# A change to a kernel

A Trainium2 kernel in raw Bass. Each change is traced through the code before it is run; then its result is given, and at the end why.

## The inputs

From the reference program:

~~~python
kernel_name = 'mk_cond_seq_d2_seqx_r4_9d95fd'
~~~

The reference program's inputs, by name, type and shape:

~~~text
x: float32 [8, 512, 256]
cond_1024: float32 [8, 256]
mask_BxS_bf1: bool [8, 512]
mask_BxS_bk0: bool [8, 512]
L0_cond_torus_dist: float32 [1, 512, 512]
L0_cond_ln1_g: float32 [256]
L0_cond_ln1_b: float32 [256]
L0_cond_Wqkv: float32 [256, 768]
L0_cond_Wout: float32 [256, 256]
L0_cond_torus_scale: float32 [16]
L0_cond_ln2_g: float32 [256]
L0_cond_ln2_b: float32 [256]
L0_cond_W1: float32 [256, 1024]
L0_cond_b1: float32 [1024]
L0_cond_W2: float32 [1024, 256]
L0_cond_b2: float32 [256]
L0_cond_Wt: float32 [256, 512]
L0_cond_bt: float32 [512]
L1_cond_qkv_w: float32 [256, 768]
L1_cond_proj_w: float32 [256, 256]
L1_cond_proj_b: float32 [256]
L1_cond_fc1_w: float32 [256, 1024]
L1_cond_fc1_b: float32 [1024]
L1_cond_fc2_w: float32 [1024, 256]
L1_cond_fc2_b: float32 [256]
L1_cond_ada1_w: float32 [256, 256]
L1_cond_ada1_b: float32 [256]
L1_cond_ada2_w: float32 [256, 1536]
L1_cond_ada2_b: float32 [1536]
~~~

## The kernel

This version passes the check below. Parts that the changes do not touch are left out, as marked.

~~~python
from contextlib import ExitStack
import concourse.bass as bass
from concourse import mybir
ALU = mybir.AluOpType
ACT = mybir.ActivationFunctionType
F32 = mybir.dt.float32
F32R = mybir.dt.float32r
U8 = mybir.dt.uint8
I32 = mybir.dt.int32
# ... lines 10 to 16 stand in the diff
    F = d["L0_cond_W1"].shape[1]
    HD = D // H
    TT = L // P
    DC = D // P
    FCH = F // P
    HG = 4
    G = H // HG
    SLOT = P // HG
    KROWS = 4 * HD
    UNITS = 2 * H
    HALF = L // 2
    GQ = 2 * G
    TILES = 2 * UNITS
# ... lines 30 to 43 left out
    STEPS = UNITS + 5
# ... lines 45 to 60 left out
    for order in ORDER:
        passed = [(p, 0) for p in order if kind(p) == 1]
        for turn in range(B):
            passed += [(p, turn + kind(p)) for p in order if 0 <= turn + kind(p) < B]
        passed += [(p, B - 1) for p in order if kind(p) == -1]
        PLACE.append({x: n for n, x in enumerate(passed)})
    def place(blk, piece, b):
        if isinstance(b, int):
            return PLACE[blk][piece, b]
        return PLACE[blk][piece, 2] - 2 * ND + b * ND
    for blk in range(2):
        for p in ORDER[blk]:
            for turn in range(1, B - 1):
                b = turn + kind(p)
# ... lines 75 to 78 left out
    with ExitStack() as ctx:
        def sb(name, shape, dt=F32):
            return ctx.enter_context(nc.sbuf_tensor(name, shape, dt))
        def sem(name):
            return ctx.enter_context(nc.semaphore(name))
# ... lines 84 to 89 left out
        score_bank = [ctx.enter_context(nc.psum_tensor(f"score{i}", [P, L], F32)) for i in range(2)]
        turned_bank = [ctx.enter_context(nc.psum_tensor(f"turned{i}", [P, L], F32)) for i in range(2)]
        pv_bank = ctx.enter_context(nc.psum_tensor("pv", [P, L], F32))
        token_bank = ctx.enter_context(nc.psum_tensor("token", [P, L], F32))
        dense_bank = [ctx.enter_context(nc.psum_tensor(f"dense{i}", [P, L], F32)) for i in range(2)]
        w_qkv = sb("w_qkv", [P, 2, DC, 3 * D], F32R)
        w_out = sb("w_out", [P, 2, DC, D], F32R)
        w_up = sb("w_up", [P, 2, DC, F], F32R)
        w_down = sb("w_down", [P, FCH, D])
        up_bias = sb("up_bias", [P, FCH])
        down_bias = sb("down_bias", [P, D])
# ... lines 101 to 107 stand in the diff
        ab = sb("ab", [P, 2, DC, B])
        x_in_t = sb("x_in_t", [P, TT, D])
        x_res = sb("x_res", [P, TT, D])
        x_norm = sb("x_norm", [P, TT, D])
        branch = dist[:, 0:2, :].rearrange("p a (c n) -> p (a c) n", n=D)
        mod = dist[:, 2:4, :].rearrange("p a (c n) -> p (a c) n", n=D)
        feat_a = sb("feat_a", [P, 2, DC, L], F32R)
        feat_m = sb("feat_m", [P, 2, DC, L], F32R)
        qk_high = sb("qk_high", [P, 4, L], F32R)
        qk_low = sb("qk_low", [P, 4, L], F32R)
        q_rows = sb("q_rows", [KROWS + 1, 2, HG, L], F32R)
        k_rows = sb("k_rows", [KROWS + 1, 2, HG, L], F32R)
        v_ext = sb("v_ext", [P, TT, H, SLOT])
        bias = sb("bias", [P, 2, 2, L])
        shifted = sb("shifted", [P, 3, 2, L])
        probs = sb("probs", [P, RING, TT, HALF])
        head_out = sb("head_out", [P, 2, HALF])
        inv_sum = sb("inv_sum", [P, 2, HG])
# ... lines 126 to 132 stand in the diff
        rstd = sb("rstd", [P, 2, TT])
        mask_row = sb("mask_row", [KROWS + 1, L], U8)
        mask_neg = sb("mask_neg", [KROWS + 1, L], F32R)
        mask_col = sb("mask_col", [P, TT], U8)
        mask_colf = sb("mask_colf", [P, TT])
        early_max = sb("early_max", [1, B])
        early_flag = sb("early_flag", [1, B], I32)
        cond_t = sb("cond_t", [P, DC, B])
        cond_g = sb("cond_g", [P, DC, B])
# ... lines 142 to 150 left out
        early = shifted[0:B, 0:2, :, :].rearrange("p a b c -> p (a b c)")
        ada2_bias = early[:, 0:1536]
        ada = bias[0:B, :, :, :].rearrange("p a b c -> p (a b c)")[:, 0:1536]
# ... lines 154 to 175 left out
        S = []
        for blk in range(2):
            n = {"blk": blk}
            for name in ("x_loaded", "res_loaded", "mask_loaded", "mask_ready", "col_loaded", "col_ready",
                         "vmask_ready", "mod_loaded", "halves_stored0", "halves_stored1", "base_free",
                         "group0_loaded", "group1_loaded", "group_used", "scores_ready", "scores_used",
                         "bias_ready", "bias_used", "shifted_ready", "turned_ready", "probs_ready", "probs_used",
                         "head_out_ready", "token_ready", "inv_ready", "attn_ready", "dense_ready",
                         "dense_used0", "dense_used1", "t1_high", "t2_high", "t3_high", "qk_high", "t1_low", "t2_low",
                         "stats_ready0", "stats_ready1",
                         "mean_ready0", "mean_ready1", "var_ready0", "var_ready1", "rstd_ready0", "rstd_ready1",
                         "norm_ready0", "norm_ready1", "mid_ready", "res_ready0", "res_ready1", "scaled",
# ... lines 188 to 190 left out
        def after(eng, s, b, per_batch, n):
            eng.wait_ge(s, b * per_batch + n)
        def after_alone(eng, s, b, per_batch, n):
            eng.wait_ge(s, b * per_batch + n)
            eng.sem_inc(carried, 1)
        def used(s, piece):
            return (s["dense_used0"], s["dense_used1"])[bank_of(s["blk"], piece)]
        def count_in_bank(s, piece, b):
            n = PLACE[s["blk"]]
            if isinstance(b, int):
# ... lines 201 to 214 left out
        def run(eng, blk, prologue, turn, epilogue):
            prologue()
            by_mask(eng, blk, 0, turn, False, True)
            with eng.Fori(1, B - 1) as b:
                by_mask(eng, blk, b, turn, True, True)
            by_mask(eng, blk, B - 1, turn, True, False)
            epilogue()
        def by_mask(eng, blk, b, turn, *has):
            if blk == 0:
                turn(b, *has, False)
                return
            flag = eng.value_load(flags[0:1, bass.ds(b, 1)], min_val=0, max_val=1)
            with eng.If(flag > 0):
                turn(b, *has, False)
            with eng.Else():
                turn(b, *has, True)
        def pieces(blk, k, b, has_back, has_front):
            for p in AT_STEP[blk].get(k, []):
                if {-1: has_back, 0: True, 1: has_front}[kind(p)]:
# ... lines 234 to 237 left out
        def _(sp):
            def load_small(dst, src):
                sp.dma_start(dst, src).then_inc(small_loaded, 16)
# ... lines 241 to 243 left out
            def load_weights(blk, pre, up_b, down, down_b):
                for dst, src in ((w_down[:, :, :], d[pre + down].rearrange("(c p) n -> p c n", p=P)),
                                 (up_bias[:, :], d[pre + up_b].rearrange("(c p) -> p c", p=P)),
                                 (down_bias[:, :], d[pre + down_b].unsqueeze(0).broadcast_to([P, D])),
                                 (out_bias[:, :], d["L1_cond_proj_b"].unsqueeze(0).broadcast_to([P, D]))):
                    sp.dma_start(dst, src).then_inc(w_loaded[blk], 16)
            with nc.allow_non_contiguous_dma(reason="small vectors laid on partitions"):
                load_small(cond_t[:, 0, :], d["cond_1024"][:, 0:P].rearrange("b p -> p b"))
                load_small(cond_t[:, 1, :], d["cond_1024"][:, P:D].rearrange("b p -> p b"))
                load_small(w_t, d["L0_cond_Wt"].rearrange("(c p) n -> p c n", p=P))
                load_small(bt_col[:, :], d["L0_cond_bt"].rearrange("(c p) -> p c", p=P))
                load_small(ln1_gb[:, 0, :], d["L0_cond_ln1_g"].rearrange("(c p) -> p c", p=P))
                load_small(ln1_gb[:, 1, :], d["L0_cond_ln1_b"].rearrange("(c p) -> p c", p=P))
                load_small(ln2_gb[:, 0, :], d["L0_cond_ln2_g"].rearrange("(c p) -> p c", p=P))
                load_small(ln2_gb[:, 1, :], d["L0_cond_ln2_b"].rearrange("(c p) -> p c", p=P))
                load_small(ada1, d["L1_cond_ada1_w"].rearrange("(c p) n -> p c n", p=P))
                load_small(ada1_col[:, :], d["L1_cond_ada1_b"].rearrange("(c p) -> p c", p=P))
# ... lines 261 to 267 stand in the diff
                sp.wait_ge(dve_consts, DVE_CONSTS)
                sp.wait_ge(pool_consts, POOL_CONSTS)
                sp.wait_ge(setup_step, SETUP_STEPS)
                sp.dma_start(mod_rows, mod_out).then_inc(mod_stored, 16)
                sp.dma_start(flags, early_flag[:, :]).then_inc(mod_stored, 16)
                sp.wait_ge(mod_stored, 32)
                sp.sem_inc(setup_done, 1)
                for blk, s in enumerate(S):
                    x_src = (d["x"], x_mid)[blk]
                    y_dst = (x_mid, out)[blk]
                    mask = (d["mask_BxS_bf1"], d["mask_BxS_bk0"])[blk]
# ... lines 279 to 284 left out
                    def load_mod(b, s=s):
                        sp.dma_start(mod.rearrange("p a n -> p (a n)"),
                                     mod_rows[b].unsqueeze(0).broadcast_to([P, 4 * D])).then_inc(s["mod_loaded"], 16)
                    def load_mask(b, s=s, mask=mask, blk=blk):
                        sp.dma_start(mask_row[KROWS:KROWS + 1, :], mask[bass.ds(b, 1), :])\
                            .then_inc(s["mask_loaded"], 16)
                        if blk == 1:
                            sp.dma_start(mask_col[:, :], mask[b].rearrange("(t p) -> p t", p=P))\
                                .then_inc(s["col_loaded"], 16)
                    def store_halves(b, s=s, blk=blk):
                        for c in range(4):
# ... lines 296 to 299 left out
                            sp.dma_start(qk_halves[blk, b, 0, c % 2, rows, :], qk_high[:, c, :].bitcast(F32))\
# ... lines 301 to 303 left out
                    def load_group(b, g, s=s, blk=blk):
                        after_alone(sp, (s["halves_stored0"], s["halves_stored1"])[g // 2], b, 64, 64)
                        if g == 2:
                            sp.sem_inc(s["base_free"], 1)
                        after_alone(sp, s["mask_ready"], b, 1, 1)
                        after_alone(sp, s["group_used"], b, G, g + 1)
                        loaded = (s["group0_loaded"], s["group1_loaded"])[g % 2]
                        rows = slice(HG * HD * g, HG * HD * (g + 1))
# ... lines 312 to 318 left out
                        sp.dma_start(k_rows[KROWS:KROWS + 1, g % 2, :, :].bitcast(F32),
                                     mask_neg[KROWS:KROWS + 1, :].bitcast(F32).unsqueeze(1)
                                     .broadcast_to([1, HG, L])).then_inc(loaded, 16)
                    def store_y(b, s=s, y_dst=y_dst):
                        after_alone(sp, s["y_ready"], b, 1, 2)
# ... lines 324 to 331 left out
                    def turn(b, has_back, has_front, short, s=s, blk=blk):
                        if has_back:
                            after_alone(sp, s["y_ready"], b, 1, 0)
                            load_res(b - 1)
                            if blk == 1:
                                load_mod(b - 1)
                        if has_front:
                            if blk == 0:
                                after_alone(sp, s["norm_ready0"], b, 1, 1)
                            load_x(b + 1)
                        load_group(b, 2)
                        load_group(b, 3)
                        if has_front:
                            after_alone(sp, s["group1_loaded"], b, 2 * 9 * 16, 2 * 9 * 16)
                            after_alone(sp, s["group0_loaded"], b, 2 * 9 * 16, 2 * 9 * 16)
                            if blk == 1:
                                after_alone(sp, s["vmask_ready"], b, 1, 1)
                            load_mask(b + 1)
                            store_halves(b + 1)
                            load_group(b + 1, 0)
                        if has_back:
                            store_y(b - 1)
                        if has_front:
                            load_group(b + 1, 1)
# ... lines 356 to 367 left out
                    run(sp, 0, prologue, turn, epilogue)
        @block.gpsimd
        def _(pool):
            pool.memset(ident[:, :], 0.0).then_inc(pool_consts, 1)
            pool.memset(minus_half[:, :], -0.5).then_inc(pool_consts, 1)
            pool.wait_ge(pool_consts, 1)
            pool.affine_select(out=ident[:, :], in_=ident[:, :], compare_op=ALU.not_equal, fill=1.0, base=0,
                               pattern=[[-1, P]], channel_multiplier=1).then_inc(pool_consts, 1)
            pool.wait_ge(setup_done, 1)
            for blk, s in enumerate(S):
                def inverse_std(b, n, s=s):
                    after_alone(pool, s[f"mean_ready{n}"], b, 1, 1)
                    pool.tensor_scalar_add(var_eps[:, n, :], mean_var[:, n, :, 1], EPS).then_inc(s[f"var_ready{n}"], 1)
                    after(pool, s[f"var_ready{n}"], b, 1, 1)
# ... lines 382 to 390 stand in the diff
                    after_alone(pool, s["probs_used"], b, GQ, 1)
                    after_alone(pool, s["col_loaded"], b, 16, 16)
                    pool.tensor_copy(mask_colf[:, :], mask_col[:, :]).then_inc(s["col_ready"], 1)
                    after_alone(pool, s["col_ready"], b, 1, 1)
# ... lines 395 to 401 stand in the diff
                    after_alone(pool, s["res_ready1"], b, 1, 1)
                def add_shift(b, n, s=s):
                    if n == 0:
                        after(pool, s["res_loaded"], b, 16, 16)
                        after(pool, s["mod_loaded"], b, 16, 16)
                    else:
                        piece_ready(pool, s, ("t2", DC - 1), b)
                    pool.tensor_tensor(x_res[:, :, :], x_res[:, :, :],
                                       mod[:, 2 * n + 1:2 * n + 2, :].broadcast_to([P, TT, D]), ALU.add)\
                        .then_inc(s[f"res_ready{n}"], 1)
                    after_alone(pool, s[f"res_ready{n}"], b, 1, 1)
                def back(b, has_front, blk=blk):
                    if blk == 0:
                        inverse_std(b, 1)
                        add_bias(b)
                    else:
                        add_shift(b, 0)
                        inverse_std(b, 0)
                        add_shift(b, 1)
                    if has_front:
                        mask(b + 2)
                    if blk == 1:
                        inverse_std(b, 1)
                def prologue(blk=blk):
# ... lines 426 to 436 stand in the diff
                        mask(b + 1)
                run(pool, 0, prologue, turn, lambda: back(B - 1, False))
        @block.tensor
        def _(pe):
            pe.wait_ge(small_loaded, 16 * SMALL_LOADS)
            pe.wait_ge(cond_ready, 1)
            for c in range(4):
                for k in range(DC):
                    mm = pe.matmul(dense_bank[0][:, B * c:B * c + B], w_t[:, k, P * c:P * c + P], cond_g[:, k, :],
# ... lines 446 to 453 left out
            for c in range(3):
                bank = (score_bank[0], score_bank[1], turned_bank[0])[c]
# ... lines 456 to 465 left out
            for blk, s in enumerate(S):
# ... lines 467 to 486 left out
                def dense(piece, b, s=s, blk=blk):
# ... lines 488 to 504 left out
                    elif name == "t2":
                        after(pe, s["norm_ready1" if blk == 0 else "mid_ready"], b, 1, 1)
# ... lines 507 to 529 left out
                def scores(b, u, short, s=s):
                    g, half, j = u // 8, u // 4 % 2, u % 4
# ... lines 532 to 534 left out
                    if short:
                        after(pe, s["scores_used"], b, TILES, max(2 * u, 2))
                        for i in range(2):
                            q0 = HALF * half + P * i
                            mm = pe.matmul(score_bank[u % 2][:, HALF * i:HALF * i + HALF],
                                           q_rows[:, g % 2, j, q0:q0 + P], k_rows[:, g % 2, j, L - HALF:L],
                                           start=True, stop=True)
                        mm.then_inc(s["scores_ready"], 2)
                        return
                    for i in range(2):
                        t = 2 * u + i
                        after(pe, s["scores_used"], b, TILES, t + 1)
                        q0 = HALF * half + P * i
                        pe.matmul(score_bank[t % 2][:, :], q_rows[:, g % 2, j, q0:q0 + P],
                                  k_rows[:, g % 2, j, :], start=True, stop=True).then_inc(s["scores_ready"], 1)
                def release_group(b, g, s=s):
                    after(pe, s["scores_ready"], b, TILES, 16 * (g + 1))
                    pe.sem_inc(s["group_used"], 1)
                def turn_unit(b, u, short, s=s):
                    if short:
                        after(pe, s["scores_used"], b, TILES, 2 * u + 2 + 2)
                        after(pe, s["probs_ready"], b, TILES, max(2 * u, 2))
                        for i in range(2):
                            mm = pe.transpose(turned_bank[u % 2][:, P * i:P * i + P], shifted[:, u % 3, i, 0:P],
# ... lines 559 to 561 left out
                    after(pe, s["shifted_ready"], b, UNITS, u + 1)
                    for pair in range(2):
                        z = 2 * u + pair
                        after(pe, s["probs_ready"], b, TILES, z + 1)
                        for kk in range(2):
                            kt = 2 * pair + kk
                            for i in range(2):
                                mm = pe.transpose(turned_bank[z % 2][:, HALF * kk + P * i:HALF * kk + P * i + P],
                                                  shifted[:, u % 3, i, P * kt:P * kt + P], ident[:, :])
                        mm.then_inc(s["turned_ready"], 1)
                def attend(b, gq, key_tiles, short, s=s, blk=blk):
                    if gq == 0:
                        for t in [TT - 1] if short else key_tiles:
# ... lines 575 to 577 left out
                    if key_tiles[0] == 0:
                        after(pe, s["probs_ready"], b, TILES, 8 * gq + 8 + 2)
                        after(pe, s["head_out_ready"], b, GQ, gq + 1)
                    for kt in key_tiles if not short else [TT - 1]:
                        for j in range(HG):
                            mm = pe.matmul(pv_bank[SLOT * j:SLOT * j + SLOT, 0:HALF],
                                           v_ext[:, kt, HG * (gq // 2) + j, :],
                                           probs[:, (4 * gq + j) % RING, kt, :], start=(kt == 0 or short), stop=(kt == TT - 1),
# ... lines 586 to 595 left out
                def turn(b, has_back, has_front, short, blk=blk):
                    for k in range(STEPS):
                        if k < UNITS:
                            scores(b, k, short)
                        if k >= 10 and (k - 10) % 8 == 0:
                            release_group(b, (k - 10) // 8)
                        for first, last, lag in ATTEND:
                            if k >= lag and (k - lag) % 4 == 0 and (k - lag) // 4 < GQ:
                                if not short:
                                    attend(b, (k - lag) // 4, range(first, last), False)
                                elif last == TT:
                                    attend(b, (k - lag) // 4, range(TT), True)
                        if TURN <= k < TURN + UNITS:
                            turn_unit(b, k - TURN, short)
                        if k >= OUT + 2 and (k - OUT - 2) % 4 == 0:
                            to_tokens(b, (k - OUT - 2) // 4)
                        for piece, of in pieces(blk, k, b, has_back, has_front):
                            dense(piece, of)
                        if has_back and k in DOWN_STEP[blk]:
                            down_chunks(b - 1, *DOWN_STEP[blk][k])
                    for gq in range(GQ):
                        if OUT + 2 + 4 * gq >= STEPS:
                            to_tokens(b, gq)
# ... lines 619 to 627 left out
                run(pe, blk, prologue, turn, epilogue)
        @block.scalar
        def _(act):
            def high_weights(blk):
                act.wait_ge(raw_loaded[blk], 16 * RAW_LOADS)
                for wide, raw_w in ((w_qkv, raw_qkv), (w_out, raw_out), (w_up, raw_up)):
                    act.activation(wide[:, 0, :, :], raw_w, ACT.Copy).then_inc(w_high[blk], 1)
# ... lines 635 to 637 left out
            for c in range(DC):
                act.activation(u_t[:, c, :], dense_bank[1][:, B * c:B * c + B], ACT.Silu,
                               bias=ada1_col[:, c:c + 1]).then_inc(silu_ready, 1)
# ... lines 641 to 643 left out
            for blk, s in enumerate(S):
                if blk == 1:
                    act.wait_ge(w_loaded[blk], 16 * W_LOADS)
                def dense(piece, b, s=s, blk=blk):
                    name, i = piece
                    bank = dense_bank[bank_of(blk, piece)]
                    if name in ("t1", "t2", "t3"):
                        piece_ready(act, s, piece, b)
                        high = (feat_a if name == "t1" else feat_m)[:, 0, i, :]
                        if blk == 0 and name != "t3":
                            factor, offset = ((ab[:, x, i, bass.ds(b, 1)] if name == "t1" else ln2_gb[:, x, i:i + 1])
                                              for x in range(2))
                            act.activation(feat_tmp[:, i, :], bank[:, :], ACT.Identity, scale=factor, bias=offset)\
                                .then_inc(used(s, piece), 1)
                            piece_read(act, s, piece, b)
                            act.activation(high, feat_tmp[:, i, :], ACT.Copy).then_inc(s[name + "_high"], 1)
                        else:
                            act.activation(high, bank[:, :], ACT.Copy).then_inc(s[name + "_high"], 1)
                    elif name == "qk":
                        piece_ready(act, s, piece, b)
# ... lines 664 to 670 stand in the diff
                                after(act, s["col_ready"], b, 1, 1)
                            after(act, s["probs_used"], b, GQ, 1)
                        piece_ready(act, s, piece, b)
                        act.activation(v_ext[:, i, :, 0:HD], bank[:, 0:D].rearrange("p (h e) -> p h e", h=H),
                                       ACT.Copy, scale=1.0 if blk == 0 else mask_colf[:, i:i + 1])\
                            .then_inc(used(s, piece), 1)
                    elif name == "up":
# ... lines 678 to 689 stand in the diff
                    elif u >= RING and (u - RING) % HG == 0:
                        after(act, s["probs_used"], b, GQ, 1 + (u - RING) // HG + 1)
                    if short:
                        after(act, s["turned_ready"], b, TILES, 2 * u + 2)
                        act.activation(probs[:, u % RING, TT - 1, :], turned_bank[u % 2][:, 0:HALF], ACT.Exp)\
                            .then_inc(s["probs_ready"], 2)
                        return
                    for pair in range(2):
                        z = 2 * u + pair
                        after(act, s["turned_ready"], b, TILES, z + 1)
                        act.activation(probs[:, u % RING, 2 * pair:2 * pair + 2, :],
                                       turned_bank[z % 2][:, :].rearrange("p (a c) -> p a c", a=2), ACT.Exp)\
                            .then_inc(s["probs_ready"], 1)
                def take_out(b, gq, s=s):
                    after(act, s["probs_used"], b, GQ, gq + 1 + 1)
                    after(act, s["attn_ready"], b, GQ, gq + 1)
# ... lines 706 to 721 stand in the diff
                        if OUT + 4 * gq >= STEPS:
                            take_out(b, gq)
                def prologue(blk=blk):
                    for piece in ORDER[blk]:
                        if kind(piece) == 1:
                            dense(piece, 0)
                def epilogue(blk=blk):
                    for piece in ORDER[blk]:
                        if kind(piece) == -1:
# ... lines 731 to 733 left out
                run(act, blk, prologue, turn, epilogue)
        @block.vector
        def _(dve):
            steps = 0
            def step(ins):
                nonlocal steps
                steps += 1
                ins.then_inc(setup_step, 1)
                dve.wait_ge(setup_step, steps)
# ... lines 743 to 745 left out
                    dve.tensor_tensor(wide[:, 1, :, :], raw_w, wide[:, 0, :, :].bitcast(F32), ALU.subtract)\
                        .then_inc(w_split[blk], 1)
            dve.memset(no_bias[:, :], 0.0).then_inc(dve_consts, 1)
            step(dve.memset(v_ext[:, :, :, :], 0.0))
            dve.memset(v_ext[:, :, :, HD], 1.0).then_inc(dve_consts, 1)
            dve.memset(q_rows[KROWS:KROWS + 1, :, :, :].bitcast(F32), 1.0).then_inc(dve_consts, 1)
            for s in S:
                for name, n in (("base_free", 1), ("group_used", 2), ("scores_used", 2), ("bias_used", 2),
                                ("probs_ready", 2), ("probs_used", 1), ("head_out_ready", 1), ("attn_ready", 2),
# ... lines 755 to 761 stand in the diff
            step(dve.tensor_scalar_add(tp[:, 0:2, :], tp[:, 0:2, :], 1.0))
            step(dve.tensor_tensor(ab[:, 0, :, :], tp[:, 0:2, :],
                                   ln1_gb[:, 0, :].unsqueeze(2).broadcast_to([P, DC, B]), ALU.mult))
            step(dve.tensor_tensor(ab[:, 1, :, :], tp[:, 0:2, :],
                                   ln1_gb[:, 1, :].unsqueeze(2).broadcast_to([P, DC, B]), ALU.mult))
            step(dve.tensor_tensor(ab[:, 1, :, :], ab[:, 1, :, :], tp[:, 2:4, :], ALU.add))
            low_weights(0)
            for c in range(3):
                dve.wait_ge(ada_ready, c + 1)
                bank = (score_bank[0], score_bank[1], turned_bank[0])[c]
                step(dve.tensor_tensor(ada[:, L * c:L * c + L], bank[0:B, :], ada2_bias[:, L * c:L * c + L], ALU.add))
            for n in range(2):
                shift, scale, gate = (ada[:, (3 * n + m) * D:(3 * n + m + 1) * D] for m in range(3))
                step(dve.scalar_tensor_tensor(out=mod_out[:, 2 * n * D:(2 * n + 1) * D], in0=scale, scalar=1.0,
                                              in1=gate, op0=ALU.add, op1=ALU.mult))
                step(dve.tensor_tensor(mod_out[:, (2 * n + 1) * D:(2 * n + 2) * D], shift, gate, ALU.mult))
            step(dve.tensor_reduce(early_max[:, :], all_masks[:, :, 0:EARLY], mybir.AxisListType.X, ALU.max))
            step(dve.tensor_copy(early_flag[:, :], early_max[:, :]))
            assert steps == SETUP_STEPS
            dve.wait_ge(setup_done, 1)
            for blk, s in enumerate(S):
                def norm_stats(b, n, src, s=s):
                    for t in range(TT):
                        ins = dve.bn_stats(stats[:, n, t, :], src[:, t, :])
                    ins.then_inc(s[f"stats_ready{n}"], 1)
                    after_alone(dve, s[f"stats_ready{n}"], b, 1, 1)
                    for t in range(TT):
                        ins = dve.bn_aggr(mean_var[:, n, t, :], stats[:, n, t, :])
                    ins.then_inc(s[f"mean_ready{n}"], 1)
                def norm_apply(b, n, src, s=s):
                    after(dve, s[f"rstd_ready{n}"], b, 1, 1)
                    for t in range(TT):
                        ins = dve.tensor_scalar(x_norm[:, t, :], src[:, t, :], mean_var[:, n, t, 0:1],
                                                rstd[:, n, t:t + 1], ALU.subtract, ALU.mult)
                    ins.then_inc(s[f"norm_ready{n}"], 1)
                def modulate(b, n, out_t, done, s=s):
                    after(dve, s[f"norm_ready{n}"], b, 1, 1)
                    dve.tensor_tensor(x_norm[:, :, :], x_norm[:, :, :],
                                      mod[:, 2 * n:2 * n + 1, :].broadcast_to([P, TT, D]), ALU.mult)\
# ... lines 801 to 803 left out
                    dve.tensor_tensor(out_t, x_norm[:, :, :], x_res[:, :, :], ALU.add).then_inc(s[done], 1)
                def norm(what, n, b, s=s, blk=blk):
                    if blk == 0 and n == 0:
# ... lines 807 to 809 left out
                        else:
                            if not isinstance(b, int) or b > 1:
                                after(dve, s["y_stored"], b, 16, -16)
                            norm_apply(b, 0, x_in_t)
                    elif blk == 0:
# ... lines 815 to 818 left out
                        else:
                            if isinstance(b, int) and b + 2 >= B:
# ... lines 821 to 841 left out
                def dense(piece, b, s=s, blk=blk):
                    name, i = piece
                    bank = dense_bank[bank_of(blk, piece)]
                    if name in ("t1", "t2", "t3"):
                        after(dve, s[name + "_high"], b, DC, i + 1)
                        feat = feat_a if name == "t1" else feat_m
                        if blk == 0 and name != "t3":
                            dve.tensor_tensor(feat[:, 1, i, :], feat_tmp[:, i, :], feat[:, 0, i, :].bitcast(F32),
                                              ALU.subtract).then_inc(s[name + "_low"], 1)
                        else:
                            dve.tensor_tensor(feat[:, 1, i, :], bank[:, :], feat[:, 0, i, :].bitcast(F32),
                                              ALU.subtract).then_inc(used(s, piece), 1)
# ... lines 854 to 860 stand in the diff
                        if i == 0 and blk == 0:
                            after(dve, s["res_loaded"], b, 16, 16)
                        piece_ready(dve, s, piece, b)
                        dst, other = (x_res[:, i, :], x_res[:, i, :]) if blk == 0 else (branch[:, i, :], out_bias[:, :])
                        dve.tensor_tensor(dst, other, bank[:, 0:D], ALU.add).then_inc(used(s, piece), 1)
                    elif name == "down":
                        if i == 0 and blk == 0:
                            after(dve, s["res_ready1"], b, 1, 1)
                        piece_ready(dve, s, piece, b)
                        dst, other = (x_norm[:, i, :], x_res[:, i, :]) if blk == 0 else (branch[:, i, :], down_bias[:, :])
                        dve.tensor_tensor(dst, other, bank[:, 0:D], ALU.add).then_inc(used(s, piece), 1)
# ... lines 872 to 875 left out
                def shift_scores(b, u, short, s=s, blk=blk):
                    if short:
                        heads = score_bank[u % 2][:, :].rearrange("p (i k) -> p i k", i=2)[:, :, HALF - P:HALF]
                        peak = row_max[:, 2 * (u % 2):2 * (u % 2) + 2]
                        after(dve, s["scores_ready"], b, TILES, 2 * u + 2)
                        dve.tensor_reduce(peak, heads, mybir.AxisListType.X, ALU.max).then_inc(s["bias_used"], 1)
                        after(dve, s["bias_used"], b, UNITS, u + 1 + 2)
                        dve.tensor_tensor(shifted[:, u % 3, :, 0:P], heads,
                                          peak.unsqueeze(2).broadcast_to([P, 2, P]), ALU.subtract)\
                            .then_inc(s["scores_used"], 2)
                        dve.sem_inc(s["shifted_ready"], 1)
# ... lines 887 to 897 stand in the diff
                        t = 2 * u + i
                        after(dve, s["scores_used"], b, TILES, t + 1 + 2)
                        ins = dve.tensor_scalar(shifted[:, u % 3, i, :], shifted[:, u % 3, i, :],
                                                row_max[:, t % 4:t % 4 + 1], None, ALU.subtract)
                        ins.then_inc(s["bias_used"] if i == 0 else s["shifted_ready"], 1)
                def divide(b, gq, s=s):
                    after(dve, s["token_ready"], b, GQ, gq + 1)
                    heads = token_bank[:, 0:2 * P].rearrange("p (i j e) -> p i j e", i=2, e=SLOT)
                    dve.reciprocal(inv_sum[:, :, :], heads[:, :, :, HD]).then_inc(s["inv_ready"], 1)
                    after(dve, s["inv_ready"], b, GQ, gq + 1)
                    g, t0 = gq // 2, 2 * (gq % 2)
                    for i in range(2):
                        ins = dve.tensor_tensor(attn[:, t0 + i, HG * HD * g:HG * HD * (g + 1)]
                                                .rearrange("p (j e) -> p j e", j=HG), heads[:, i, :, 0:HD],
                                                inv_sum[:, i, :].unsqueeze(2).broadcast_to([P, HG, HD]), ALU.mult)
                    ins.then_inc(s["attn_ready"], 1)
                def turn(b, has_back, has_front, short, blk=blk, s=s):
                    for k in range(STEPS):
                        if k < UNITS:
                            shift_scores(b, k, short)
                        if k >= OUT + 3 and (k - OUT - 3) % 4 == 0:
                            if k == OUT + 3 and has_back:
                                piece_ready(dve, s, ("t3", DC - 1), b - 1)
                            divide(b, (k - OUT - 3) // 4)
                        for piece, of in pieces(blk, k - 1, b, has_back, has_front):
                            dense(piece, of)
                        for what, n in NORM_STEP[blk].get(k, []):
                            ahead = blk == 0 and n == 0
                            if has_front if ahead else has_back:
                                norm(what, n, b + 1 if ahead else b - 1)
                    for gq in range(GQ):
                        if OUT + 3 + 4 * gq >= STEPS:
                            divide(b, gq)
                    for piece, of in pieces(blk, STEPS - 1, b, has_back, has_front):
                        dense(piece, of)
                    if has_back:
                        for what, n in NORM_STEP[blk].get(STEPS, []):
                            norm(what, n, b - 1)
# ... lines 936 to 947 left out
                                low_weights(1)
                            if piece == ("wout", TT - 1):
                                n = 1 if blk == 0 else 0
                                norm("stats", n, B - 1)
                                norm("norm", n, B - 1)
                    if blk == 1:
                        norm("stats", 1, B - 1)
                        norm("norm", 1, B - 1)
                run(dve, blk, prologue, turn, epilogue)
# ... lines 957 to 963 stand in the diff
        'L1_cond_proj_b', 'L1_cond_fc1_w', 'L1_cond_fc1_b', 'L1_cond_fc2_w', 'L1_cond_fc2_b', 'L1_cond_ada1_w',
        'L1_cond_ada1_b', 'L1_cond_ada2_w', 'L1_cond_ada2_b']
def kernel(**inputs):
    import numpy as np
    import concourse.bacc as bacc
    from concourse.bass_utils import run_bass_kernel_spmd
    nc = bacc.Bacc("TRN2", target_bir_lowering=False, num_devices=1)
    arrays, d = {}, {}
    for name in _INS:
# ... lines 973 to 979 left out
~~~

## The check

Each version is built for the chip and then run in the instruction-level simulator with its race detector on. The run must end, and the outputs must be finite and agree with the reference within bounds. A version can fail by a data race, a semaphore race, a deadlock, NaN or inf, wrong values, a read of memory that it has not written, or a refusal by the build. The simulator fills memory that was never written with NaN and refuses most reads of bytes that still belong to an earlier tile.

## Change 1, to the kernel above

~~~diff
--- before.py
+++ after.py
@@ -10,7 +10,7 @@
 P = 128
 EPS = 1e-5
 PAD = 1e30
-QUERY_SCALE = 0.25
+QUERY_SCALE = (-0.25, 0.25)
 def build(nc, d, out):
     B, L, D = d["x"].shape
     H = d["L0_cond_torus_scale"].shape[0]
@@ -101,7 +101,7 @@
         out_bias = sb("out_bias", [P, D])
         ident = sb("ident", [P, P])
         minus_half = sb("minus_half", [P, TT])
-        neg_scale = sb("neg_scale", [P, H])
+        scale = sb("scale", [P, H])
         dist = sb("dist", [P, TT, L])
         no_bias = sb("no_bias", [P, L])
         ln2_gb = sb("ln2_gb", [P, 2, DC])
@@ -126,7 +126,7 @@
         attn = sb("attn", [P, TT, D])
         hidden = sb("hidden", [P, FCH, L])
         feat_tmp = hidden[:, FCH - DC:FCH, :]
-        row_max = sb("row_max", [P, 4])
+        row_max = sb("row_max", [P, 6])
         stats = sb("stats", [P, 2, TT, 6])
         mean_var = sb("mean_var", [P, 2, TT, 2])
         var_eps = sb("var_eps", [P, 2, TT])
@@ -261,7 +261,7 @@
                 load_small(ada2, d["L1_cond_ada2_w"].rearrange("(c p) n -> p c n", p=P))
                 load_small(ada2_bias, d["L1_cond_ada2_b"].unsqueeze(0).broadcast_to([B, 6 * D]))
                 load_small(all_masks, d["mask_BxS_bk0"].unsqueeze(0))
-                load_small(neg_scale[:, :], d["L0_cond_torus_scale"].unsqueeze(0).broadcast_to([P, H]))
+                load_small(scale[:, :], d["L0_cond_torus_scale"].unsqueeze(0).broadcast_to([P, H]))
                 load_small(dist[:, :, :], d["L0_cond_torus_dist"][0].rearrange("(t p) k -> p t k", p=P))
                 load_raw_weights(0, "L0_cond_", "Wqkv", "Wout", "W1")
                 load_weights(0, "L0_cond_", "b1", "W2", "b2")
@@ -382,9 +382,24 @@
                     pool.tensor_tensor(rstd[:, n, :], var_eps[:, n, :], minus_half[:, :], ALU.pow)\
                         .then_inc(s[f"rstd_ready{n}"], 1)
                     after_alone(pool, s[f"rstd_ready{n}"], b, 1, 1)
+                def make_bias(b, u, s=s):
+                    g, half, j = u // 8, u // 4 % 2, u % 4
+                    h = HG * g + j
+                    if not isinstance(b, int) or b * UNITS + u >= 2:
+                        after_alone(pool, s["scores_used"], b, TILES, 2 * u)
+                    pool.tensor_scalar(bias[:, u % 2, :, :], dist[:, 2 * half:2 * half + 2, :], scale[:, h:h + 1], 0.0,
+                                       ALU.mult, ALU.add).then_inc(s["bias_ready"], 1)
+                def subtract_max(b, u, s=s):
+                    for i in range(2):
+                        t = 2 * u + i
+                        after_alone(pool, s["scores_used"], b, TILES, t + 1 + 2)
+                        ins = pool.tensor_scalar(shifted[:, u % 3, i, :], shifted[:, u % 3, i, :], -1.0,
+                                                 row_max[:, t % 6:t % 6 + 1], ALU.mult, ALU.add)
+                    ins.then_inc(s["shifted_ready"], 1)
                 def mask(b, s=s, blk=blk):
                     after_alone(pool, s["mask_loaded"], b, 16, 16)
-                    pool.tensor_scalar(mask_neg[KROWS:KROWS + 1, :], mask_row[KROWS:KROWS + 1, :], PAD, -PAD,
+                    pad = -PAD if blk == 0 else PAD
+                    pool.tensor_scalar(mask_neg[KROWS:KROWS + 1, :], mask_row[KROWS:KROWS + 1, :], pad, -pad,
                                        ALU.mult, ALU.add).then_inc(s["mask_ready"], 1)
                     after_alone(pool, s["mask_ready"], b, 1, 1)
                 def value_mask(b, s=s):
@@ -395,7 +410,7 @@
                     pool.tensor_copy(v_ext[:, :, :, HD], mask_colf[:, :].unsqueeze(2).broadcast_to([P, TT, H]))\
                         .then_inc(s["vmask_ready"], 1)
                 def add_bias(b, s=s):
-                    after(pool, s["norm_ready1"], b, 1, 1)
+                    after_alone(pool, s["norm_ready1"], b, 1, 1)
                     pool.tensor_tensor(x_res[:, :, :], x_res[:, :, :],
                                        down_bias[:, :].unsqueeze(1).broadcast_to([P, TT, D]), ALU.add)\
                         .then_inc(s["res_ready1"], 1)
@@ -426,11 +441,27 @@
                     mask(0)
                     if blk == 0:
                         inverse_std(0, 0)
-                def turn(b, has_back, has_front, short, blk=blk):
+                def turn(b, has_back, has_front, short, blk=blk, s=s):
                     if blk == 1:
                         value_mask(b)
-                    if has_front and blk == 0:
-                        inverse_std(b + 1, 0)
+                    if blk == 0:
+                        make_bias(b, 0)
+                        make_bias(b, 1)
+                        for k in range(UNITS):
+                            subtract_max(b, k)
+                            if k + 2 < UNITS:
+                                make_bias(b, k + 2)
+                            if k == 2 and has_front:
+                                inverse_std(b + 1, 0)
+                            if k == 11 and has_back:
+                                inverse_std(b - 1, 1)
+                            if k == 14 and has_back:
+                                add_bias(b - 1)
+                            if k == 18 and has_front:
+                                after_alone(pool, s["bias_ready"], b, UNITS, k + 2 + 1)
+                                after_alone(pool, s["shifted_ready"], b, UNITS, k + 1)
+                                mask(b + 1)
+                        return
                     if has_back:
                         back(b - 1, has_front)
                     else:
@@ -664,7 +695,7 @@
                         if i == 0:
                             after(act, s["base_free"], b, 1, 1)
                         act.activation(qk_high[:, i, :], bank[:, :], ACT.Copy,
-                                       scale=QUERY_SCALE if i % 2 == 0 else 1.0).then_inc(s["qk_high"], 1)
+                                       scale=QUERY_SCALE[blk] if i % 2 == 0 else 1.0).then_inc(s["qk_high"], 1)
                     elif name == "v":
                         if i == 0:
                             if blk == 1:
@@ -678,12 +709,6 @@
                         piece_ready(act, s, piece, b)
                         act.activation(hidden[:, i, :], bank[:, :], ACT.Gelu_apprx_tanh if blk == 0 else ACT.Gelu,
                                        bias=up_bias[:, i:i + 1]).then_inc(used(s, piece), 1)
-                def make_bias(b, u, s=s):
-                    g, half, j = u // 8, u // 4 % 2, u % 4
-                    h = HG * g + j
-                    after(act, s["bias_used"], b, UNITS, u + 1)
-                    act.activation(bias[:, u % 2, :, :], dist[:, 2 * half:2 * half + 2, :], ACT.Copy,
-                                   scale=neg_scale[:, h:h + 1]).then_inc(s["bias_ready"], 1)
                 def exps(b, u, short, s=s):
                     if u == 0:
                         after(act, s["probs_used"], b, GQ, 1)
@@ -706,16 +731,11 @@
                     act.activation(head_out[:, gq % 2, :], pv_bank[:, 0:HALF], ACT.Copy)\
                         .then_inc(s["head_out_ready"], 1)
                 def turn(b, has_back, has_front, short, blk=blk):
-                    if blk == 0:
-                        make_bias(b, 0)
-                        make_bias(b, 1)
                     for k in range(STEPS):
                         if k >= OUT and (k - OUT) % 4 == 0:
                             take_out(b, (k - OUT) // 4)
                         for piece, of in pieces(blk, k, b, has_back, has_front):
                             dense(piece, of)
-                        if blk == 0 and k + 2 < UNITS:
-                            make_bias(b, k + 2)
                         if 1 <= k <= UNITS:
                             exps(b, k - 1, short)
                     for gq in range(GQ):
@@ -755,7 +775,6 @@
                                 ("dense_used0", 1), ("dense_used1", 1), ("y_ready", 1), ("y_stored", 16)):
                     dve.sem_inc(s[name], n)
             dve.wait_ge(small_loaded, 16 * SMALL_LOADS)
-            step(dve.tensor_scalar_mul(neg_scale[:, :], neg_scale[:, :], -1.0))
             dve.wait_ge(tp_ready, 1)
             step(dve.tensor_tensor(tp[:, :, :], dense_bank[0][:, 0:4 * B].rearrange("p (c b) -> p c b", c=4),
                                    bt_col[:, :].unsqueeze(2).broadcast_to([P, 4, B]), ALU.add))
@@ -854,7 +873,7 @@
                     elif name == "qk":
                         after(dve, s["qk_high"], b, 4, i + 1)
                         dve.scalar_tensor_tensor(out=qk_low[:, i, :], in0=bank[:, :],
-                                                 scalar=QUERY_SCALE if i % 2 == 0 else 1.0,
+                                                 scalar=QUERY_SCALE[blk] if i % 2 == 0 else 1.0,
                                                  in1=qk_high[:, i, :].bitcast(F32), op0=ALU.mult,
                                                  op1=ALU.subtract).then_inc(used(s, piece), 1)
                     elif name == "wout":
@@ -887,11 +906,18 @@
                         return
                     if blk == 0:
                         after(dve, s["bias_ready"], b, UNITS, u + 1)
+                    if blk == 0:
+                        for i in range(2):
+                            t = 2 * u + i
+                            after_alone(dve, s["scores_ready"], b, TILES, t + 1)
+                            dve.tensor_tensor_reduce(shifted[:, u % 3, i, :], score_bank[t % 2][:, :],
+                                                     bias[:, u % 2, i, :], 1.0, 3.0e38, ALU.add, ALU.min,
+                                                     row_max[:, t % 6:t % 6 + 1]).then_inc(s["scores_used"], 1)
+                        return
                     for i in range(2):
                         t = 2 * u + i
                         after_alone(dve, s["scores_ready"], b, TILES, t + 1)
-                        dve.tensor_tensor_reduce(shifted[:, u % 3, i, :], score_bank[t % 2][:, :],
-                                                 bias[:, u % 2, i, :] if blk == 0 else no_bias[:, :],
+                        dve.tensor_tensor_reduce(shifted[:, u % 3, i, :], score_bank[t % 2][:, :], no_bias[:, :],
                                                  1.0, -3.0e38, ALU.add, ALU.max, row_max[:, t % 4:t % 4 + 1])\
                             .then_inc(s["scores_used"], 1)
                     for i in range(2):
@@ -957,7 +983,7 @@
 SMALL_LOADS = 15
 POOL_CONSTS = 3
 DVE_CONSTS = 3
-SETUP_STEPS = 2 + 5 + 3 + 4 + 2
+SETUP_STEPS = 1 + 5 + 3 + 4 + 2
 _INS = ['x', 'cond_1024', 'mask_BxS_bf1', 'mask_BxS_bk0', 'L0_cond_torus_dist', 'L0_cond_ln1_g', 'L0_cond_ln1_b',
         'L0_cond_Wqkv', 'L0_cond_Wout', 'L0_cond_torus_scale', 'L0_cond_ln2_g', 'L0_cond_ln2_b', 'L0_cond_W1',
         'L0_cond_b1', 'L0_cond_W2', 'L0_cond_b2', 'L0_cond_Wt', 'L0_cond_bt', 'L1_cond_qkv_w', 'L1_cond_proj_w',
~~~

### Trace

1. The diff, hunk by hunk.
- `QUERY_SCALE` becomes `(-0.25, 0.25)`, indexed by `blk` in the ACT and DVE `qk` pieces.
- `neg_scale` is renamed `scale`; its DVE negation goes, and `SETUP_STEPS` drops by one.
- `row_max` grows to `[P, 6]`.
- Pool gains `make_bias` (writes `bias`, waits `scores_used`, raises `bias_ready`) and `subtract_max` (rewrites `shifted`, reads `row_max`, raises `shifted_ready`).
- Pool `mask` flips the sign of `PAD` for block 0.
- `add_bias` waits with `after_alone`.
- Pool `turn` for block 0 becomes a loop over `UNITS`, with `inverse_std`, `add_bias` and `mask` at k = 2, 11, 14, 18, then `return`.
- ACT `make_bias` and its wait on `bias_used` go.
- DVE `shift_scores` in block 0 reduces with add/min into `row_max[:, t % 6]` and returns.

2. Sizes. `ada` is cut into three pieces of L from 1536 columns, so L = 512, TT = 4. `HALF` = 256, D = 256 from the `cond_t` loads, DC = 2. `KROWS + 1` ≤ 128 and `HD < SLOT` = 32; a query scale of 0.25 gives HD = 16, H = 16. Then G = 4, UNITS = 32, TILES = 64, GQ = 8, STEPS = 37. All of k = 2, 11, 14, 18 lie inside the Pool loop.

3. Signs. Block 0 now forms −0.25·qk. `mask_neg` is mask·(−PAD) + PAD: 0 for kept keys, +1e30 for padded ones. The bias is +scale·dist. The sum is the negated old logit n = −l. The minimum with seed 3e38 is −max l. `subtract_max` computes −n + min n = l − max l, which is the old value. Block 1 keeps 0.25, `PAD, -PAD` and the max path. The arithmetic agrees.

4. Setup count. The old first term 2 covered the `v_ext` memset and the negation. The new printed steps are memset 1, `tp` plus four more 5, `ada` 3, modulation 4, flags 2, total 15 = 1+5+3+4+2. `scale` is loaded in `small_loaded`; Pool starts after `pool.wait_ge(setup_done, 1)`, which SP raises after the DVE steps that waited on `small_loaded`. The first read is ordered.

5. `bias` slot reuse. `scores_used` starts at 2, so after DVE tile T (global) it reads T + 3. `make_bias(b, u)` waits for 64b + 2u, that is tile 64b + 2u − 3, the second tile of unit u − 2, which read slot u % 2. For b = 1, u = 0 the wait is 64, tile 61, unit 30 of batch 0. For b = 0, u = 0, 1 the wait is skipped; `ada` aliases `bias`, but its readers are setup steps before `setup_done`. DVE reads after `bias_ready` ≥ 32b + u + 1, which Pool raises once per unit in order. Closed on both sides.

6. `subtract_max` reads. The wait `t + 1 + 2` is exactly tile t's own increment, so `shifted` and `row_max[:, t % 6]` are written first. `shifted_ready` now has Pool as its only block 0 source, 32 per batch, matching PE's `after(pe, s["shifted_ready"], b, UNITS, u + 1)`. The increment sits on the i = 1 instruction alone; the Trainium skill, "TensorE: Matmul & The Clock Gate", calls GPSIMD per-Q7 strict FIFO, and each core keeps its partitions.

7. Does DVE overwrite `row_max` before Pool has read it, inside a batch? DVE unit u writes columns 2u % 6 and (2u+1) % 6, last used by unit u − 3. DVE waits on `bias_ready` for `make_bias(u)`, which Pool issues straight after `subtract_max(u − 2)`. That order rests on Pool's queue. A semaphore chain also exists: PE `turn_unit(u − 3)` waits on `shifted_ready` u − 2, and later `scores` feed DVE's `scores_ready` wait. Whether `turn_unit(u − 3)` precedes `scores(u)` depends on `TURN`, which is left out. Within a batch the distance of three units holds.

8. The batch boundary for `row_max`. `t = 2 * u + i` restarts per batch and 64 % 6 = 4. Unit 30 has t = 60, 61, columns 0, 1; unit 31 has columns 2, 3. Unit 0 of the next batch writes columns 0, 1 and unit 1 columns 2, 3, a distance of two units. Is Pool done? `make_bias(b+1, 0)` and `(b+1, 1)` are issued after the whole loop, `subtract_max(b, 31)` included. Besides, PE runs `turn_unit(b, 31)`, which waits `shifted_ready` ≥ 32b + 32, before `scores(b+1, 0)`, and DVE waits on `scores_ready` for that matmul. The boundary is ordered through PE. `shifted[:, u % 3]` wraps likewise (30 → 0, then 0 → 0), behind the same PE order.

9. Removed waits. `bias_used` in block 0 loses both its ACT waiter and its DVE increment; the printed remaining use is the `short` path, block 1 only, since `by_mask` passes `False` for block 0.

10. The tail work in Pool. The old block 0 turn ran `inverse_std(b+1, 0)`, then `back(b − 1, has_front)`: `inverse_std(b−1, 1)`, `add_bias(b−1)`, `mask(b+1)`, or `mask(1)` for b = 0. The new turn issues each once with the same guards: b = 0 gives `inverse_std(1, 0)` and `mask(1)`; b = B−1 gives the two back pieces; the epilogue `back(B − 1, False)` finishes. Counts per batch are unchanged.

11. Can the placement deadlock? Pool at k = 2 waits `mean_ready0` for b+1, which DVE must raise at an early step; DVE unit 5 needs `make_bias(5)` from Pool k = 3, so stats at a DVE step ≤ 4 suffice. At k = 11 `mean_ready1` is needed by DVE step 13, at k = 14 `norm_ready1` by step 16. In reverse, `norm_apply` waits `rstd_ready`, which needs DVE unit 2 or 11 done. `NORM_STEP` is left out, so this is not settled by printed lines.

12. `mask(b+1)` at k = 18 waits `mask_loaded`. SP loads it after groups 2 and 3 of batch b land. `load_group(b, 3)` waits `group_used` ≥ 4b + 4; with the start value 2 that is the release of group 1, at PE step 18, after `scores_ready` for unit 15 and after `scores(b, 18)`. That matmul needs `scores_used` 38, tile 35 (unit 17), whose bias came at Pool k = 15. PE's earlier `turn_unit` calls need `shifted_ready` ≤ 18, done. DVE can run to unit 20 meanwhile, and group 3 is first needed at unit 24. No cycle. `mask_neg` is rewritten only after the group loads that read it completed, by SP's waits before `load_mask(b + 1)`.

13. Operands. Pool reads `dist`, `shifted`, `scale`, `row_max` in SBUF only; the Trainium skill, "PSUM — Partial Sum Buffer", bars GpSimd from PSUM, and none is touched. A mix of an immediate and an fp32 pointer scalar is used; the Trainium skill does not say that Pool refuses it. `branch` and `mod` alias `dist` only in block 1. `add_bias(b−1)` writes `x_res` after `norm_ready1`, and DVE `down` waits `res_ready1`. SBUF growth is 8 bytes.

14. Weighing. No printed line shows a fault. The riskiest new access is DVE's write of `row_max[:, t % 6]` against Pool's read: at the batch boundary PE's `shifted_ready` wait closes it, inside a batch DVE's `bias_ready` wait behind Pool's order. Remaining risks are a race report there and a deadlock from the unseen `NORM_STEP`. The forecast is a pass.

Verdict before the run: it passes the check (chance of passing: 70 in 100).

### Result

The version passed the check. It also gave the right result on a Trainium2 chip.

## Why change 1 passed

A near version failed with a data race:

~~~text
RaceCondition: Serialization hazard (Pool instruction with Q7 core 4 reading SBUF partitions 64-79 then Pool instruction with Q7 core 0 reading SBUF partitions 64-79): the earlier instruction is Pool instruction #72 and engine Pool is only synchronized with Pool instructions through #66 when the current instruction issues; two Q7 cores both reading, or both writing, the same 16 SBUF partitions at the same time can corrupt data and hang the Pool engine (seen on trn2 hardware). Make the Pool engine wait for the earlier instruction's completion before it issues the current one.
Earlier instruction:
[cut]
~~~

From that version to this one:

~~~diff
--- before.py
+++ after.py
@@ -442,5 +442,5 @@
                     if blk == 0:
                         inverse_std(0, 0)
-                def turn(b, has_back, has_front, short, blk=blk):
+                def turn(b, has_back, has_front, short, blk=blk, s=s):
                     if blk == 1:
                         value_mask(b)
@@ -459,4 +459,6 @@
                                 add_bias(b - 1)
                             if k == 18 and has_front:
+                                after_alone(pool, s["bias_ready"], b, UNITS, k + 2 + 1)
+                                after_alone(pool, s["shifted_ready"], b, UNITS, k + 1)
                                 mask(b + 1)
                         return
~~~

The tightest place was Pool's `mask(b + 1)`, moved into the unit loop at `k == 18`. Its operands `mask_row[KROWS:KROWS + 1, :]` and `mask_neg[KROWS:KROWS + 1, :]` start at partition 64 (`KROWS = 4 * HD`, with HD = 16, matching the 64-79 in the message). Q7 cores are counted from the operand's start partition, so core 0 serves partitions 64-79 there. The neighbours `subtract_max` and `make_bias` start at partition 0, where core 4 serves 64-79.

The rule comes from the message: two cores reading, or writing, the same 16 partitions at once can corrupt data and hang Pool, so Pool must wait for the earlier instruction's completion. The Trainium skill, "GPSIMD Engine Reference", agrees that consecutive Pool instructions are no barrier between cores.

Two waits supply that. `after_alone(pool, s["bias_ready"], b, UNITS, k + 2 + 1)` needs 32b + 21, the increment of `make_bias(b, 20)`. `after_alone(pool, s["shifted_ready"], b, UNITS, k + 1)` needs 32b + 19, that of `subtract_max(b, 18)`. The wait on `mask_ready` inside `mask` covers the following `subtract_max`.

The near version lacked both waits and got the core 4 / core 0 report; the later instruction is `mask`, the only Pool instruction whose operands start at partition 64, and the earlier is a Pool instruction before it whose operands start at partition 0. The message is cut before naming it, but the gap from #66 to #72 fits `make_bias(b, 20)`, six compute instructions after `make_bias(b, 18)`, the last one that the `scores_used` waits had covered. In the kernel before the change, `inverse_std` and `add_bias` each ended with a wait on their own semaphore.

The trace in hindsight. The pass was reached without the real risk: no step examined the two waits before `mask(b + 1)`. Step 12 checked that call only for deadlock and for reuse of `mask_neg`; step 14 ranked `row_max` first.

Step 6 is false as a general rule in "each core keeps its partitions": partitions 64-79 go to core 4 for an operand starting at 0 and to core 0 for `mask`, starting at 64.

Step 9 is wrong in giving the `short` path as the only remaining use of `bias_used`: the long path of block 1 still raises it, in `ins.then_inc(s["bias_used"] if i == 0 else s["shifted_ready"], 1)`; its conclusion for block 0 stands. Step 2 inferred HD = 16 from the query scale. Step 7's second chain, through PE, rested on the left-out `TURN`, and step 11 on the left-out `NORM_STEP`. The run settles both doubts for the simulator: no race on `row_max`, no deadlock. It also shows the build accepts step 13's mix of immediate and pointer scalar.

To carry over. When a change moves a Pool instruction whose operand starts at another partition (here 64) in among Pool instructions that start at 0, check that Pool waits for the completion of the preceding instructions before it, and for its own after it, with the counts recomputed.
